# Graph attention layer followed by a top-2 routed mixture of experts

A Trainium2 kernel in raw Bass, and a series of changes to it. Each change is traced through the code, then its result is given.

The kernel handles one 128-row tile per `attend(i)` trip. With `E` = 8 and one of the `E * CHUNKS` weight chunks handled per tile, `T` is 32 and `NBATCH` is 8. For each tile DVE forms and masks the scores in `sc` and ACT applies the exponential. PE transposes four groups through `tp[0]` and `tp[1]`, ACT and DVE split the groups into `pt_hi`, `pt_lo` and `pt32`, and PE accumulates the attention product in `acc`. Every four tiles form a batch: ACT normalises it into one half of the eight-slot `rows` ring, PE, ACT and DVE route it through `xt_ps`, `xnt_b` and `rt_ps`, and Pool adds the gates and scatters each row twice to `rows_dram`; a second loop runs the experts on the scattered rows. Every engine has its own instruction stream, and only counted semaphores order them.

## The inputs

The reference program's inputs, by name, type and shape:

~~~text
x: float32 [4096, 256]
adj: float32 [4096, 4096]
L0_gnn_W: float32 [256, 256]
L0_gnn_a: float32 [512]
L0_ffn_Wr: float32 [256, 8]
L0_ffn_br: float32 [8]
L0_ffn_ln_g: float32 [8, 256]
L0_ffn_ln_b: float32 [8, 256]
L0_ffn_W1: float32 [8, 256, 1024]
L0_ffn_b1: float32 [8, 1024]
L0_ffn_W2: float32 [8, 1024, 256]
L0_ffn_b2: float32 [8, 256]
~~~

## The kernel

This version passes the check below. Parts that the changes do not touch are left out, as marked.

~~~python
from contextlib import ExitStack
import concourse.bass as bass
from concourse import mybir
ALU = mybir.AluOpType
ACT = mybir.ActivationFunctionType
F32 = mybir.dt.float32
F16 = mybir.dt.float16
BF16 = mybir.dt.bfloat16
U32 = mybir.dt.uint32
I32 = mybir.dt.int32
P = 128
SLOPE = 0.2
LN_EPS = 1e-5
MASKED = 1.0e15
LOSCALE = 1024.0
DUMP = 256
PSCALE = 1024.0
def build(nc, x, adj, gnn_w, gnn_a, w_r, b_r, ln_g, ln_b, w1, b1, w2, b2, out):
    N, D = x.shape
    E = w_r.shape[1]
    HID = w1.shape[2]
    T = N // P
    KD = D // P
    HC = HID // P
    G = 4
    GJ = T // G
    GW = GJ * P
    HALF = N // 2
    S = 2
    R = S * P
    REGION = N + R
    ROW = D + 4
    RB = 4
    NBATCH = T // RB
    RING = 2 * RB
    XRING = 6
    CHUNKS = 4
    CW = KD * HID // 2
    GS = G - 1
    TS = GS * GJ
    XC = 8
    TC = T // XC
    NB = 2 * N // R
    FT = NB + E - 1
    NSEG = 2 * E
    XR = 4
    assert D == 256 and HID == 1024 and E == 8 and CW == 1024 and T % 4 == 0 and NB % XR == 0
    rows_dram = nc.dram_tensor("rows_dram", [E * REGION, ROW], F32, kind="Internal").ap()
    wsplit_dram = nc.dram_tensor("wsplit_dram", [E * CHUNKS, P, 2 * CW], F16, kind="Internal").ap()
# ... lines 50 to 54 left out
    with ExitStack() as ctx:
        def sb(name, shape, dt, stack=ctx):
            return stack.enter_context(nc.sbuf_tensor(name, shape, dt))
        def sem(name):
            return ctx.enter_context(nc.semaphore(name))
        def row_like(buffer, start, width):
            return buffer[:, start:start + width]
        tp = [ctx.enter_context(nc.psum_tensor(f"tp{u}", [P, GW], F32)) for u in range(2)]
        acc = [ctx.enter_context(nc.psum_tensor(f"acc{u}", [P, 2 * D], F32)) for u in range(2)]
        xt_ps = ctx.enter_context(nc.psum_tensor("xt_ps", [P, 512], F32))
        rt_ps = ctx.enter_context(nc.psum_tensor("rt_ps", [P, 512], F32))
# ... lines 66 to 201 left out
        s_t = sem("p_transposed")
        s_hi = sem("p_hi_done")
        s_lo = sem("p_lo_done")
        s_av = sem("av_done")
        s_x1 = sem("x1_step")
# ... lines 207 to 209 left out
        s_xlp = sem("xl_t_in_psum")
        s_xlt = sem("xl_t_in_sbuf")
        s_nb = sem("row_shift_done")
        s_g2 = sem("logit_scale_done")
# ... lines 214 to 216 left out
        s_lgm = sem("logit_step")
        s_oh = sem("onehot_done")
        s_pos = sem("positions_done")
        s_slot = sem("slots_done")
        s_top2 = sem("router_step")
        s_next = sem("next_rows_step")
        s_sc = [sem(f"rows_scattered{r}") for r in range(RING)]
        s_xr = [sem(f"x_tile_loaded{r}") for r in range(XRING)]
        s_wf = [sem(f"w_chunk_loaded{q}") for q in range(CHUNKS)]
        s_wc = [sem(f"w_chunk_hi_loaded{q}") for q in range(CHUNKS)]
        s_wsp = sem("w_chunk_split")
        s_wst = [sem(f"w_chunk_stored{q}") for q in range(CHUNKS)]
        s_tab = sem("table_done")
        s_tail_in = sem("tail_rows_done")
# ... lines 231 to 252 left out
        def chain(eng, sem_, base):
            n = [0]
            def link(ins):
                n[0] += 1
                ins.then_inc(sem_, 1)
                eng.wait_ge(sem_, base + n[0])
            return link, n
        X1 = 4
        TOP = 4
        def halves(t):
            return S if not isinstance(t, int) or t < NB else 1
        def total(t, each):
            return each * S * t if not isinstance(t, int) or t <= NB else each * (S * NB + t - NB)
        def after(o, k, more):
            return XR * o + k + more, (k + more) % XR, o + (k + more) // XR
# ... lines 268 to 275 left out
        def apart(eng):
            eng.sem_inc(s_apart, 1)
        def within(i, first, last):
            return not isinstance(i, int) or first <= i <= last
        TO = T // 2
        def chunks(chunk):
            for c in range(XC + 1):
                chunk(c, c * TC)
        def in_batch(b):
            return 0 <= b < NBATCH
        def x_tile(i):
            return x_early[:, i, :] if i < T // 2 else x_rest[:, i - T // 2, :]
        @block.sync
        def _(sp):
# ... lines 290 to 297 left out
            def load_adj(i, h):
                sp.dma_start(adj_sb[:, h * HALF:(h + 1) * HALF], adj_tiles[i, :, h * HALF:(h + 1) * HALF]).then_inc(s_adj[h], 16)
            def load_w(e, q):
                src = w1_view[e, q] if q < 2 else w2_view[e, q - 2]
                dst = wf[q]
                if q >= 2:
                    dst = dst.rearrange("p (c d) -> p c d", d=D)
                sp.dma_start(dst, src).then_inc(s_wf[q], 16)
            def store_w(e, q):
                sp.wait_ge(s_wsp, CHUNKS * e + q + 1)
                sp.dma_start(wsplit_dram[CHUNKS * e + q], wsp[q][:, :]).then_inc(s_wst[q], 16)
            load_adj(0, 0)
            load_adj(0, 1)
            with nc.allow_non_contiguous_dma(reason="one column for each partition"):
                sp.dma_start(g_cols[:, :, :], ln_g.rearrange("e (k p) -> p e k", p=P)).then_inc(s_par2, 16)
                sp.dma_start(b_cols[:, :, :], ln_b.rearrange("e (k p) -> p e k", p=P)).then_inc(s_par2, 16)
                sp.dma_start(b1_cols[:, :, :], b1.rearrange("e (c p) -> p e c", p=P)).then_inc(s_par2, 16)
            sp.dma_start(w_r_sb[:, :, :], w_r.rearrange("(k p) e -> p k e", p=P)).then_inc(s_par2, 16)
            sp.dma_start(b_r_rep[:, :], b_r.rearrange("(o e) -> o e", o=1).broadcast_to([P, E])).then_inc(s_par2, 16)
            def store_x1(n):
                sp.wait_ge(s_x1, X1 * n + 3)
                sp.dma_start(out_view[:, n, :], x1[n % XRING][:, :]).then_inc(s_out, 16)
            def load_x1(n):
                if n >= XRING:
                    sp.wait_ge(s_row, n - XRING + 1)
                    sp.wait_ge(s_out, 16 * (n - XRING + 2))
                sp.dma_start(x1[n % XRING][:, :], x_view[:, n, :]).then_inc(s_xr[n % XRING], 16)
            def tile_step(i):
                e, q = i // CHUNKS, i % CHUNKS
                if i >= CHUNKS:
                    store_x1(i - CHUNKS)
                if i + 1 < T:
                    for h in range(2):
                        sp.wait_ge(s_mk[h], i + 1)
                        load_adj(i + 1, h)
                if e > 0:
                    store_w(e - 1, q)
                load_w(e, q)
                load_x1(i)
            sp.wait_ge(s_pc, 8)
            sp.dma_start(out[N:N + R, :].rearrange("(s p) d -> p s d", p=P),
                         zrow[:, 0:S * D].rearrange("p (s d) -> p s d", s=S)).then_inc(s_out, 16)
            sp.wait_ge(s_xnt_ps, T)
            for i in range(T):
                tile_step(i)
                if i == CHUNKS:
                    sp.dma_start(b2_rep[:, :], b2.rearrange("(o e) d -> o (e d)", o=1).broadcast_to([P, E * D])).then_inc(s_b2, 16)
            for q in range(CHUNKS):
                store_w(E - 1, q)
            def load_chunk(j):
                sp.dma_start(w_sb[:, j * 2 * CW:(j + 1) * 2 * CW], wsplit_dram[j]).then_inc(s_we[j // CHUNKS], 16)
            for h in range(2):
                sp.wait_ge(s_mk[h], T)
            for q in range(CHUNKS):
                sp.wait_ge(s_wst[q], 16 * E)
                load_chunk(q)
            sp.wait_ge(s_b, T)
# ... lines 355 to 358 left out
            sp.wait_ge(s_tail_in, 1)
            for k in range(0, E, 2):
                row = sp.value_load(tail_row[0:1, k:k + 1], min_val=0, max_val=E * REGION - R)
                sp.dma_start(rows_dram[bass.ds(row, R), :].rearrange("(s p) d -> p s d", p=P),
                             zrow[:, :].rearrange("p (s d) -> p s d", s=S)).then_inc(s_tail, 16)
            sp.wait_ge(s_tail, 16 * E)
            for r in range(RING):
                sp.wait_ge(s_sc[r], 32 * T // RING)
            sp.wait_ge(s_av, G * T)
            sp.wait_ge(s_tab, 1)
            for r in range(XR):
                sp.wait_ge(s_xs[r], 16)
            for e in range(E):
                sp.wait_ge(s_we[e], 16 * CHUNKS)
# ... lines 373 to 378 left out
        def _(pool):
# ... lines 380 to 408 left out
            def cast_w(e, q):
                if e > 0:
                    pool.wait_ge(s_wst[q], 16 * e)
                src = w1_view[e, q] if q < 2 else w2_view[e, q - 2]
                dst = wsp[q][:, 0:CW]
                if q >= 2:
                    dst = dst.rearrange("p (c d) -> p c d", d=D)
                pool.dma_start(dst, src).then_inc(s_wc[q], 16)
            def w_rest(e, q):
                pool.wait_ge(s_wf[q], 16 * e + 16)
                pool.wait_ge(s_wc[q], 16 * e + 16)
                pool.tensor_tensor(wf[q], wf[q], wsp[q][:, 0:CW], ALU.subtract).then_inc(s_wp, 1)
            def row_scales(b):
                m = mv[b % 2]
                r = rs[b % 2]
                pool.wait_ge(s_mv1, RB * b + RB)
                pool.tensor_scalar(va[:, 0:RB], m[:, :, 1], 1.0 + LN_EPS, LN_EPS * LN_EPS, ALU.mult, ALU.add).then_inc(s_ve, 1)
                pool.tensor_scalar(va[:, RB:2 * RB], m[:, :, 1], 1.0, LN_EPS, ALU.mult, ALU.add).then_inc(s_ve, 1)
                pool.wait_ge(s_ve, 2 * b + 2)
                pool.tensor_tensor(r[:, :], va[:, :], half_neg[:, 0:2 * RB], ALU.pow).then_inc(s_r1, 1)
                pool.wait_ge(s_r1, b + 1)
                pool.tensor_tensor(mr[:, :], m[:, :, 0], r[:, 0:RB], ALU.mult).then_inc(s_mr, 1)
                pool.tensor_tensor(gs[:, :], va[:, 0:RB], r[:, 0:RB], ALU.mult).then_inc(s_mr, 1)
                pool.wait_ge(s_mr, 2 * b + 1)
                pool.tensor_scalar(nb[b % 2][:, :], mr[:, :], -1.0, 0.0, ALU.mult, ALU.add).then_inc(s_nb, 1)
                pool.wait_ge(s_mr, 2 * b + 2)
                pool.tensor_tensor(g2[b % 2][:, :], gs[:, :], r[:, RB:2 * RB], ALU.mult).then_inc(s_g2, 1)
            def gates(b):
                at = RB * (b % 2)
                row = rows[:, at:at + RB, :]
                pool.wait_ge(s_ge, b + 1)
                pool.tensor_scalar(both[:, :], exp_gap[:, :], 1.0, 1.0, ALU.mult, ALU.add).then_inc(s_gt, 1)
                pool.tensor_copy(row[:, :, D], dest[:, RB * b:RB * b + RB]).then_inc(s_meta, 1)
                pool.wait_ge(s_gt, 4 * b + 1)
                pool.tensor_tensor(first[:, :], both[:, :], neg_one[:, :], ALU.pow).then_inc(s_gt, 1)
                pool.wait_ge(s_top2, TOP * b + 3)
                pool.tensor_scalar(row[:, :, D + 3], idxf[:, :, 0], 1.0, 1.0, ALU.mult, ALU.add).then_inc(s_meta, 1)
                pool.wait_ge(s_gt, 4 * b + 2)
                pool.tensor_tensor(row[:, :, D + 1], exp_gap[:, :], first[:, :], ALU.mult).then_inc(s_gt, 1)
                pool.wait_ge(s_gt, 4 * b + 3)
                pool.tensor_tensor(row[:, :, D + 2], first[:, :], row[:, :, D + 1], ALU.subtract).then_inc(s_gt, 1)
            def scatter_rows(b, k):
                pool.wait_ge(s_slot, b + 1)
                pool.wait_ge(s_meta, 2 * b + 2)
                pool.wait_ge(s_gt, 4 * b + 4)
                for c in range(2):
                    pool.indirect_dma_start(
                        out=rows_dram[:, :], out_offset=bass.IndirectOffsetOnAxis(ap=slot[b % 2][:, k, c:c + 1], axis=0),
                        in_=rows[:, RB * (b % 2) + k, :], in_offset=None).then_inc(s_sc[RB * (b % 2) + k], 16)
            def attend(i):
                b, q = i // RB - 2, i % RB
                if in_batch(b):
                    if q == 0:
                        gates(b)
                    scatter_rows(b, q)
                if q == 0 and in_batch(b + 1):
                    row_scales(b + 1)
                if i + 1 < T:
                    w_rest((i + 1) // CHUNKS, (i + 1) % CHUNKS)
                if i + 2 < T:
                    cast_w((i + 2) // CHUNKS, (i + 2) % CHUNKS)
            cast_w(0, 0)
            cast_w(0, 1)
            w_rest(0, 0)
            for i in range(T + RB):
                attend(i)
            gates(NBATCH - 1)
            for k in range(RB):
                scatter_rows(NBATCH - 1, k)
            for r in range(RING):
                pool.wait_ge(s_sc[r], 32 * T // RING)
            for q in range(CHUNKS):
                pool.wait_ge(s_wst[q], 16 * E)
            pool.wait_ge(s_av, G * T)
            pool.wait_ge(s_tab, 1)
            pool.iota(dump[:, :], [[P, S]], base=N, channel_multiplier=1,
                      allow_small_or_imprecise_dtypes=True).then_inc(s_du, 1)
# ... lines 486 to 508 left out
            def scatter_y(t, r):
# ... lines 510 to 514 left out
                for s in range(halves(t)):
                    pool.indirect_dma_start(
                        out=out[:, :], out_offset=bass.IndirectOffsetOnAxis(ap=yidx[r][:, s:s + 1], axis=0),
                        in_=y_sb[r % 2][:, s, :], in_offset=None, compute_op=ALU.add).then_inc(s_ysc, 16)
            def ffn(o, k):
                if within(XR * o + k, 0, FT - 3):
                    index(*after(o, k, 2))
                scatter_y(XR * o + k, k)
# ... lines 523 to 527 left out
        def _(pe):
# ... lines 529 to 549 left out
            def first_steps(c, start):
                for k in range(min(TC, T + 2 - start)):
                    first_step(start + k, k)
            def first_step(i, k):
                u = k % 2
                if within(i, 0, T - 1):
                    project_t(i, k)
                if isinstance(i, int) and i == 1:
                    pe.wait_ge(s_wa, 1)
                if within(i, 1, T):
                    project(i - 1, 1 - u)
            chunks(first_steps)
            def p_transpose(i, u, g):
                if g % 2 == 0:
                    pe.wait_ge(s_e[g // 2], i + 1)
                if g == 1:
                    if within(i, 1, T):
                        pe.wait_ge(s_hi, G * i)
                elif g > 1 or within(i, 1, T):
                    pe.wait_ge(s_lo, GS * i + max(g - 1, 0))
                for c in range(GJ):
                    m = pe.transpose(tp[g % 2][:, c * P:(c + 1) * P], sc[u][:, (GJ * g + c) * P:(GJ * g + c + 1) * P], ident[:, :])
                m.then_inc(s_t, 1)
            def av(i, u, g):
                o = acc[u][:, 0:D]
                if g < GS:
                    pe.wait_ge(s_lo, GS * i + g + 1)
                else:
                    pe.wait_ge(s_hi, G * i + G)
                if g == 0 and within(i, 2, T):
                    pe.wait_ge(s_x1, X1 * (i - 2) + 3)
                for c in range(GJ):
                    j = GJ * g + c
                    cols = slice(c * P, (c + 1) * P)
                    if g < GS:
                        pe.matmul(o, pt_hi[g][:, cols], wh[:, j, 0, :], start=(j == 0), stop=False)
                        pe.matmul(o, pt_hi[g][:, cols], wh[:, j, 1, :], start=False, stop=False)
                        m = pe.matmul(o, pt_lo[g][:, cols], wh[:, j, 0, :], start=False, stop=False)
                    else:
                        m = pe.matmul(o, pt32[:, cols], wh32[:, c, :], start=False, stop=(c == GJ - 1))
                m.then_inc(s_av, 1)
            def router_t(b, h):
                pe.wait_ge(s_row, RB * b + 2 * h + 2)
                for j in range(2):
                    for k in range(KD):
                        m = pe.transpose(xt_ps[:, (j * KD + k) * P:(j * KD + k + 1) * P],
                                         rows[:, RB * (b % 2) + 2 * h + j, k * P:(k + 1) * P], ident[:, :])
                m.then_inc(s_xlp, 1)
            def router_mm(b, h):
                pe.wait_ge(s_xlt, 2 * b + h + 1)
                if b > 0:
                    pe.wait_ge(s_slot, b)
                for j in range(2):
                    o = rt_ps[:, (2 * h + j) * E:(2 * h + j + 1) * E]
                    for k in range(KD):
                        m = pe.matmul(o, xnt_b[:, (j * KD + k) * P:(j * KD + k + 1) * P], w_r_sb[:, k, :], start=(k == 0),
                                      stop=(k == KD - 1))
                m.then_inc(s_lg, 1)
            def router_pos(b):
                pe.wait_ge(s_oh, b + 1)
                for k in range(RB):
                    o = rt_ps[:, 64 + k * E:64 + (k + 1) * E]
                    pe.matmul(o, tri[:, :], oh[:, k, :], start=True, stop=(k == 0))
                    for j in range(k):
                        pe.matmul(o, ones[:, :], oh[:, j, :], start=False, stop=(j == k - 1))
                for k in range(RB):
                    m = pe.matmul(rt_ps[:, 64 + RB * E:64 + RB * E + E], ones[:, :], oh[:, k, :], start=(k == 0), stop=(k == RB - 1))
                m.then_inc(s_pos, 1)
            def attend(i):
                u, b, q = i % 2, i // RB - 1, i % RB
                now = i < T
                if now:
                    p_transpose(i, u, 0)
                    p_transpose(i, u, 1)
                if 1 <= i <= T:
                    av(i - 1, 1 - u, 3)
                if in_batch(b) and q in (1, 2):
                    router_t(b, q - 1)
                if now:
                    av(i, u, 0)
                if in_batch(b) and q in (1, 2):
                    router_mm(b, q - 1)
                if in_batch(b) and q == 3:
                    router_pos(b)
                if now:
                    p_transpose(i, u, 2)
                    av(i, u, 1)
                    p_transpose(i, u, 3)
                    av(i, u, 2)
            pe.wait_ge(s_whl, T)
            for i in range(T + RB):
                attend(i)
            def ffn_t(t, r, o):
                pe.wait_ge(s_xs[r], 16 * o + 16)
                if within(t, 1, FT):
                    pe.wait_ge(s_xg, t)
                ns = halves(t)
                for k in range(KD):
                    for s in range(ns):
                        m = pe.transpose(xt_ps[:, (k * ns + s) * P:(k * ns + s + 1) * P], xs[r][:, s, k * P:(k + 1) * P],
                                         ident[:, :])
                m.then_inc(s_xtp, 1)
            def expert_of(t):
                return pe.value_load(table_e[0:1, bass.ds(t, 1)], min_val=0, max_val=E - 1)
            def up(t):
                e = expert_of(t)
                pe.wait_ge(s_wr, e * CHUNKS + CHUNKS)
                pe.wait_ge(s_xh, t + 1)
                rt = halves(t) * P
                for c in range(HC):
                    if c % (HC // 2) == 0 and within(t, 1, FT):
                        pe.wait_ge(s_ge1, 2 * t - 1 + c // (HC // 2))
                    o = tp[c // 4][:, (c % 4) * rt:(c % 4 + 1) * rt]
                    for k in range(KD):
                        at = e * (CHUNKS * 2 * CW) + k * 2 * CW + c * P
                        w_hi = w_sb[:, bass.ds(at, P)]
                        w_lo = w_sb[:, bass.ds(at + CW, P)]
                        cols = slice(k * rt, (k + 1) * rt)
                        pe.matmul(o, w_hi, x_hi[:, cols], start=(k == 0), stop=False)
                        pe.matmul(o, w_hi, x_lo[:, cols], start=False, stop=False)
                        m = pe.matmul(o, w_lo, x_down[:, cols], start=False, stop=(k == KD - 1))
                    if c % (HC // 2) == HC // 2 - 1:
                        m.then_inc(s_g1, 1)
# ... lines 673 to 683 left out
                                  start=(c == 0), stop=False, skip_group_check=True)
                    for s in range(ns):
                        m = pe.matmul(acc[s][:, 0:D], h_lo[u][:, (c * ns + s) * P:(c * ns + s + 1) * P], w_hi,
                                      start=False, stop=(c == HC - 1), skip_group_check=True)
                m.then_inc(s_down, 1)
            pe.wait_ge(s_tab, 1)
            for r in range(RING):
                pe.wait_ge(s_sc[r], 32 * T // RING)
            ffn_t(0, 0, 0)
            ffn_t(1, 1, 0)
            up(0)
            def ffn(o, k):
                t = XR * o + k
                if within(t, 0, FT - 2):
                    up(t + 1)
                if within(t, 0, FT - 3):
                    ffn_t(*after(o, k, 2))
                down(t, k % 2)
            tiles(pe, ffn)
        @block.scalar
        def _(act):
            def mask(n, u, h):
                act.wait_ge(s_adj[h], 16 * (n + 1))
                if within(n, 2, T):
                    act.wait_ge(s_b, n - 1)
                cols = slice(h * HALF, (h + 1) * HALF)
                act.activation(bias_sb[u][:, cols], adj_sb[:, cols], ACT.Relu, bias=big[:, 0:1], scale=-3.0e38).then_inc(s_mk[h], 1)
            def first_steps(c, start):
                if XC - 2 <= c < XC:
                    mask(0, 0, c - XC + 2)
                for k in range(min(TC, T + 2 - start)):
                    first_step(start + k, k % 2)
# ... lines 716 to 730 left out
            chunks(first_steps)
            def exps(n, u, h):
                if h == 0:
                    act.wait_ge(s_b, n + 1)
                cols = slice(h * HALF, (h + 1) * HALF)
                act.activation(sc[u][:, cols], sc[u][:, cols], ACT.Exp, bias=mn[u][:, 0:1], scale=-1.0,
                               accum_out=rsum[u][:, h:h + 1]).then_inc(s_e[h], 1)
            def p_hi(i, g):
                act.wait_ge(s_t, G * i + g + 1)
                if within(i, 1, T):
                    act.wait_ge(s_av, G * i + g - 3)
                dst = pt_hi[g] if g < GS else pt32
                act.activation(dst[:, :], tp[g % 2][:, :], ACT.Copy, scale=PSCALE).then_inc(s_hi, 1)
            def normalise(b, k):
                act.wait_ge(s_nb, b + 1)
                if b > 1:
                    act.wait_ge(s_sc[RB * (b % 2) + k], 32 * (b // 2))
                at = RB * (b % 2) + k
                act.activation(rows[:, at, 0:D], x1[(RB * b + k) % XRING][:, :], ACT.Identity, bias=nb[b % 2][:, k:k + 1],
                               scale=rs[b % 2][:, k:k + 1]).then_inc(s_row, 1)
            def gate_exp(b):
                act.wait_ge(s_top, b + 1)
                if b > 0:
                    act.wait_ge(s_gt, 4 * b)
                act.activation(exp_gap[:, :], gap_l[:, :], ACT.Exp).then_inc(s_ge, 1)
            def w_scaled(n):
                q = n % CHUNKS
                act.wait_ge(s_wp, n + 1)
                act.activation(wsp[q][:, CW:2 * CW], wf[q], ACT.Copy, scale=LOSCALE).then_inc(s_wsp, 1)
            def router(b, h):
                act.wait_ge(s_xlp, 2 * b + h + 1)
                if b + h > 0:
                    act.wait_ge(s_lg, 2 * b + h)
                act.activation(xnt_b[:, :], xt_ps[:, :], ACT.Copy).then_inc(s_xlt, 1)
            def attend(i):
                u, b, q = i % 2, i // RB - 1, i % RB
                now = i < T
                ahead = i + 2 < T
                if now:
                    p_hi(i, 0)
                    p_hi(i, 1)
                if ahead:
                    mask(i + 2, u, 0)
                if in_batch(b) and q in (1, 2):
                    router(b, q - 1)
                if in_batch(b) and q == 3:
                    gate_exp(b)
                if ahead:
                    mask(i + 2, u, 1)
                if now:
                    p_hi(i, 2)
                if i + 1 < T:
                    exps(i + 1, 1 - u, 0)
                if now:
                    p_hi(i, 3)
                if i + 1 < T:
                    exps(i + 1, 1 - u, 1)
                if now:
                    w_scaled(i)
                if in_batch(b) and q == 0:
                    for k in range(RB):
                        normalise(b, k)
            mask(1, 1, 0)
            mask(1, 1, 1)
            exps(0, 0, 0)
            exps(0, 0, 1)
            for i in range(T + RB):
                attend(i)
# ... lines 799 to 811 left out
            def expert_of(t):
                return act.value_load(table_e[0:1, bass.ds(t, 1)], min_val=0, max_val=E - 1)
# ... lines 814 to 823 left out
            def gelu(t, half):
                e = expert_of(t)
                act.wait_ge(s_g1, 2 * t + 1 + half)
                if half == 0 and within(t, 1, FT):
                    act.wait_ge(s_hh, t)
                rt = halves(t) * P
                for c in range(half * HC // 2, (half + 1) * HC // 2):
                    ins = act.activation(hf[:, c * rt:(c + 1) * rt], tp[half][:, (c % 4) * rt:(c % 4 + 1) * rt], ACT.Gelu,
                                         bias=b1_cols[:, bass.ds(e, 1), c])
                ins.then_inc(s_ge1, 1)
            act.wait_ge(s_tab, 1)
            for r in range(RING):
                act.wait_ge(s_sc[r], 32 * T // RING)
            for q in range(CHUNKS):
                act.wait_ge(s_wst[q], 16 * E)
            act.wait_ge(s_tail, 16 * E)
            act.wait_ge(s_av, G * T)
            for t in range(XR):
                load_x(t, t, 0)
# ... lines 843 to 858 left out
        def _(dve):
            link, n = chain(dve, s_ds, 0)
            link(dve.memset(big[:, :], MASKED))
            def project_a():
# ... lines 863 to 869 left out
                for k in range(KD):
                    ins = dve.tensor_scalar(wa_rep[:, k, :], ones[:, :], wcat[:, k, D + 1:D + 2], None, ALU.mult)
                ins.then_inc(s_wa, 1)
            def stats(i):
                dve.bn_stats(bst[:, i, :], x_tile(i)).then_inc(s_st, 1)
            def moments(c):
# ... lines 876 to 885 left out
                dve.wait_ge(s_mom, 3 * c + 3)
                dve.tensor_scalar(v, v, 1.0 / D, None, ALU.mult).then_inc(s_var, 1)
                dve.tensor_scalar(m, m, 0.5, None, ALU.mult).then_inc(s_mean, 1)
            def normalise(i, k):
                if within(i, TC, T):
                    dve.wait_ge(s_xnt_ps, i - TC + 1)
                dve.tensor_scalar(xn4[k][:, :], x_tile(i), mean[:, i:i + 1], rstd[:, i:i + 1],
                                  ALU.subtract, ALU.mult).then_inc(s_xn, 1)
# ... lines 894 to 931 left out
            dve.wait_ge(s_whl, T)
            dve.tensor_scalar(s_col8[:, :], s_col, SLOPE - 1.0, None, ALU.mult).then_inc(s_s8, 1)
            dve.wait_ge(s_s8, 1)
            dve.wait_ge(s_wh, T)
            dve.wait_ge(s_par2, 16 * 5)
            dve.wait_ge(s_tr, 2 * T)
            def scores(n, u, h):
                if within(n, 2, T):
                    dve.wait_ge(s_t, G * (n - 2) + 2 * h + 2)
                cols = slice(h * HALF, (h + 1) * HALF)
                dve.scalar_tensor_tensor(out=sc[u][:, cols], in0=t_row[:, cols], scalar=s_col8[:, bass.ds(n, 1)],
                                         in1=t2_row[:, cols], op0=ALU.add, op1=ALU.min).then_inc(s_c, 1)
            def masked(n, u):
                dve.wait_ge(s_c, 2 * n + 2)
                dve.wait_ge(s_dg, n + 1)
                apart(dve)
                dve.tensor_tensor_reduce(sc[u][:, :], sc[u][:, :], bias_sb[u][:, :], 1.0, 3.0e38,
                                         ALU.add, ALU.min, mn[u][:, 0:1]).then_inc(s_b, 1)
            def diagonal(n, u):
                for h in range(2):
                    dve.wait_ge(s_mk[h], n + 1)
                diag = bias_sb[u][:, n * P:(n + 1) * P]
                dve.tensor_tensor(diag, diag, off_diag[:, :], ALU.mult).then_inc(s_dg, 1)
            def p_lo(i, g):
                dve.wait_ge(s_hi, G * i + g + 1)
                dve.scalar_tensor_tensor(out=pt_lo[g][:, :], in0=tp[g % 2][:, :], scalar=PSCALE, in1=pt_hi[g][:, :],
                                         op0=ALU.mult, op1=ALU.subtract).then_inc(s_lo, 1)
            def row_sum(n, u):
                dve.wait_ge(s_e[1], n + 1)
                dve.tensor_scalar(rinv[:, 0:1], rsum[u][:, 0:1], rsum[u][:, 1:2], PSCALE, ALU.add, ALU.mult).then_inc(s_x1, 1)
            def row_reciprocal(n):
                dve.wait_ge(s_x1, X1 * n + 1)
                dve.reciprocal(rinv[:, 1:2], rinv[:, 0:1]).then_inc(s_x1, 1)
            def add_attention(n, u):
                x = x1[n % XRING]
                dve.wait_ge(s_av, G * n + G)
                dve.wait_ge(s_x1, X1 * n + 2)
                dve.wait_ge(s_xr[n % XRING], 16 * (n // XRING + 1))
                dve.scalar_tensor_tensor(out=x[:, :], in0=acc[u][:, 0:D], scalar=rinv[:, 1:2], in1=x[:, :],
                                         op0=ALU.mult, op1=ALU.add).then_inc(s_x1, 1)
            def stats1(n):
                dve.wait_ge(s_x1, X1 * n + 3)
                dve.bn_stats(bs1[:, :], x1[n % XRING][:, :]).then_inc(s_x1, 1)
            def moments1(n):
                b = n // RB
                dve.wait_ge(s_x1, X1 * n + 4)
                if b > 1:
                    dve.wait_ge(s_nb, b - 1)
                dve.bn_aggr(mv[b % 2][:, n % RB, :], bs1[:, :]).then_inc(s_mv1, 1)
            def each(col, width):
                return col.rearrange("p (k a) -> p k a", a=1).broadcast_to([P, RB, width])
            def every(row):
                return row.rearrange("p (a e) -> p a e", a=1).broadcast_to([P, RB, E])
            def logits(b):
                dve.wait_ge(s_lg, 2 * b + 2)
                dve.wait_ge(s_g2, b + 1)
                dve.tensor_tensor(lg[:, :, :], rt_ps[:, 0:RB * E].rearrange("p (k e) -> p k e", e=E), each(g2[b % 2][:, :], E),
                                  ALU.mult).then_inc(s_lgm, 1)
                dve.wait_ge(s_lgm, 2 * b + 1)
                dve.tensor_tensor(lg[:, :, :], lg[:, :, :], every(b_r_rep[:, :]), ALU.add).then_inc(s_lgm, 1)
            def largest(b):
                dve.wait_ge(s_lgm, 2 * b + 2)
                for k in range(RB):
                    ins = dve.max(top8[:, k, :], lg[:, k, :])
                ins.then_inc(s_top2, 1)
            def experts(b):
                dve.wait_ge(s_top2, TOP * b + 1)
                for k in range(RB):
                    ins = dve.max_index(idx8[:, k, :], top8[:, k, :], lg[:, k, :])
                ins.then_inc(s_top2, 1)
            def keep_top(b):
                if b > 0:
                    dve.wait_ge(s_ge, b)
                    dve.wait_ge(s_meta, 2 * b)
                dve.tensor_tensor(gap_l[:, :], top8[:, :, 1], top8[:, :, 0], ALU.subtract).then_inc(s_top, 1)
                dve.wait_ge(s_top2, TOP * b + 2)
                dve.tensor_copy(idxf[:, :, :], idx8[:, :, 0:2]).then_inc(s_top2, 1)
            def one_hots(b):
                dve.wait_ge(s_top2, TOP * b + 3)
                dve.tensor_tensor(oh1[:, :, :], every(iota_e[:, :]), idxf[:, :, 0:1].broadcast_to([P, RB, E]), ALU.is_equal)
                dve.tensor_tensor(oh2[:, :, :], every(iota_e[:, :]), idxf[:, :, 1:2].broadcast_to([P, RB, E]),
                                  ALU.is_equal).then_inc(s_top2, 1)
                dve.wait_ge(s_top2, TOP * b + 4)
                dve.tensor_tensor(oh[:, :, :], oh1[:, :, :], oh2[:, :, :], ALU.add).then_inc(s_oh, 1)
            def choose_rows(b):
                dve.wait_ge(s_pos, b + 1)
                dve.tensor_tensor(posb[:, :, :], rt_ps[:, 64:64 + RB * E].rearrange("p (k e) -> p k e", e=E), every(count[:, :]),
                                  ALU.add).then_inc(s_next, 1)
                dve.wait_ge(s_next, 3 * b + 1)
                dve.tensor_tensor(count[:, :], rt_ps[:, 64 + RB * E:64 + RB * E + E], count[:, :], ALU.add)
                dve.tensor_tensor(junk[0][:, :, :], oh1[:, :, :], posb[:, :, :], ALU.mult)
                dve.tensor_tensor(junk[1][:, :, :], oh2[:, :, :], posb[:, :, :], ALU.mult).then_inc(s_next, 1)
                dve.wait_ge(s_next, 3 * b + 2)
                for c in range(2):
                    ins = dve.tensor_reduce(slotf[:, :, c], junk[c][:, :, :], mybir.AxisListType.X, ALU.add)
                ins.then_inc(s_next, 1)
                dve.wait_ge(s_next, 3 * b + 3)
                if b > 1:
                    for k in range(RB):
                        dve.wait_ge(s_sc[RB * (b % 2) + k], 32 * (b // 2))
                dve.tensor_copy(slot[b % 2][:, :, :], slotf[:, :, :]).then_inc(s_slot, 1)
            def attend(i):
                u = i % 2
                v = 1 - u
                now, ahead, behind = i < T, i + 1 < T, 1 <= i <= T
                b, q = i // RB - 1, i % RB
                here = in_batch(b)
                if behind:
                    row_sum(i - 1, v)
                if ahead:
                    diagonal(i + 1, v)
                if behind:
                    row_reciprocal(i - 1)
                if now:
                    p_lo(i, 0)
                    p_lo(i, 1)
                if ahead:
                    masked(i + 1, v)
                if behind:
                    add_attention(i - 1, v)
                    stats1(i - 1)
                if here and q == 2:
                    logits(b)
                if behind:
                    moments1(i - 1)
                if here and q == 2:
                    largest(b)
                if now:
                    p_lo(i, 2)
                if here and q == 2:
                    experts(b)
                if i + 2 < T:
                    scores(i + 2, u, 0)
                if here and q == 2:
                    keep_top(b)
                    one_hots(b)
                if here and q == 3:
                    choose_rows(b)
                if i + 2 < T:
                    scores(i + 2, u, 1)
            diagonal(0, 0)
            for h in range(2):
                scores(0, 0, h)
            masked(0, 0)
            for h in range(2):
                scores(1, 1, h)
            for i in range(T + RB):
                attend(i)
            dve.wait_ge(s_slot, NBATCH)
            dve.tensor_copy(tail_row[0:1, :], count[0:1, :]).then_inc(s_tail_in, 1)
            dve.wait_ge(s_t, G * T)
            link, n = chain(dve, s_ds, base)
            cnt, half, pair_n, odd, all_odd, end2, twice = (small[0:1, k * E:(k + 1) * E] for k in range(7))
            size, cum, one, jump_n = (small[0:1, (8 + 2 * k) * E:(10 + 2 * k) * E] for k in range(4))
            as_int = twice.bitcast(I32)
# ... lines 1087 to 1094 left out
            link(dve.tensor_tensor(odd[:, E - 1:E], odd[:, E - 1:E], all_odd[:, 0:1], ALU.subtract))
            dve.tensor_scalar(size[:, 0:E], pair_n, 2.0, None, ALU.mult)
            dve.tensor_copy(size[:, E:NSEG], odd)
            link(dve.memset(one, 1.0))
# ... lines 1099 to 1102 left out
            dve.tensor_tensor(end2[:, E - 1:E], pair_n[:, 0:1], cnt[:, 0:1], ALU.bypass)
            link(dve.tensor_scalar(end2[:, 0:E - 1], end2[:, 0:E - 1], float(R), None, ALU.mult))
            link(dve.tensor_tensor(jump_n[:, E:NSEG - 1], jump_n[:, E:NSEG - 1], end2[:, 0:E - 1], ALU.add))
            link(dve.tensor_scalar(end2[:, E - 1:E], end2[:, E - 1:E], float(R), -float(E * REGION), ALU.mult, ALU.add))
# ... lines 1107 to 1109 left out
            pairs = cum[:, E - 1:E]
            dve.tensor_scalar(place[:, 0:NB], iota_t[:, 0:NB], 2.0, None, ALU.mult)
            link(dve.tensor_scalar(end2[:, 0:1], pairs, float(2 * NB), None, ALU.min))
            link(dve.tensor_scalar(late[:, 0:NB], place[:, 0:NB], pairs, 1024.0, ALU.is_ge, ALU.mult))
            link(dve.tensor_tensor(place[:, 0:NB], place[:, 0:NB], late[:, 0:NB], ALU.add))
            link(dve.tensor_scalar(place[:, NB:FT], iota_t[:, 0:FT - NB], end2[:, 0:1], None, ALU.add))
            place_of = place.rearrange("o (a t) -> o a t", a=1).broadcast_to([1, NSEG, FT])
            cum_of = cum.rearrange("o (e a) -> o e a", a=1).broadcast_to([1, NSEG, FT])
# ... lines 1118 to 1124 left out
            link(dve.scalar_tensor_tensor(out=row, in0=place, scalar=float(P), in1=row, op0=ALU.mult, op1=ALU.add))
            link(dve.tensor_scalar(past, row, -1.0, count[0:1, E - 1:E], ALU.mult, ALU.add))
            link(dve.tensor_tensor(past, past, ended[:, NSEG - 1, :], ALU.mult))
            link(dve.tensor_tensor(row, row, past, ALU.add))
            dve.wait_ge(s_te, 1)
            dve.tensor_copy(table_row[0:1, :], row).then_inc(s_tab, 1)
            for r in range(RING):
                dve.wait_ge(s_sc[r], 32 * T // RING)
            for q in range(CHUNKS):
                dve.wait_ge(s_wst[q], 16 * E)
            def split_x(t):
                dve.wait_ge(s_xg, t + 1)
                if within(t, 1, FT):
                    dve.wait_ge(s_g1, 2 * t)
                cols = slice(0, halves(t) * KD * P)
                dve.tensor_copy(x_hi[:, cols], xg[:, cols]).then_inc(s_xc, 1)
                dve.tensor_scalar(x_down[:, cols], xg[:, cols], 1.0 / LOSCALE, None, ALU.mult).then_inc(s_xc, 1)
                dve.wait_ge(s_xc, 2 * t + 2)
                dve.tensor_tensor(x_lo[:, cols], xg[:, cols], x_hi[:, cols], ALU.subtract).then_inc(s_xh, 1)
# ... lines 1144 to 1151 left out
            def result(t, r):
# ... lines 1153 to 1166 left out
                for s in range(ns):
                    ins = dve.tensor_scalar(y[:, s, :], y[:, s, :], weight[r][:, s:s + 1], None, ALU.mult)
                ins.then_inc(s_y, 1)
            dve.wait_ge(s_b2, 16)
# ... lines 1171 to 1173 left out
            def ffn(o, k):
                t = XR * o + k
                if within(t, 0, FT - 3):
                    split_x(t + 2)
                if within(t, 0, FT - 2):
                    split_h(t + 1, (k + 1) % 2)
                result(t, k)
            tiles(dve, ffn)
_INS = ["x", "adj", "L0_gnn_W", "L0_gnn_a", "L0_ffn_Wr", "L0_ffn_br", "L0_ffn_ln_g", "L0_ffn_ln_b",
        "L0_ffn_W1", "L0_ffn_b1", "L0_ffn_W2", "L0_ffn_b2"]
def kernel(**inputs):
# ... lines 1185 to 1190 left out
    for name in _INS:
        a = _np.ascontiguousarray(inputs[name])
        arrays[f"in_{name}"] = a
        args.append(nc.dram_tensor(f"in_{name}", a.shape, _mybir.dt.from_np(a.dtype), kind="ExternalInput").ap())
    n, d = inputs["x"].shape
    args.append(nc.dram_tensor("out_0", (n + DUMP, d), _mybir.dt.float32, kind="ExternalOutput").ap())
# ... lines 1197 to 1200 left out
~~~

## The check

Each version is built for the chip and then run in the instruction-level simulator with its race detector on. The run must end, and the outputs must be finite and agree with the reference within bounds. A version can fail by a data race (a PSUM bank conflict among them), a semaphore race, a deadlock, NaN or inf, wrong values, a read of memory that it has not written, or a refusal by the build. The simulator fills memory that was never written with NaN and refuses most reads of bytes that still belong to an earlier tile.

## Change 1, to the kernel above

~~~diff
--- before.py
+++ after.py
@@ -562,11 +562,12 @@
             def p_transpose(i, u, g):
                 if g % 2 == 0:
                     pe.wait_ge(s_e[g // 2], i + 1)
-                if g == 1:
-                    if within(i, 1, T):
-                        pe.wait_ge(s_hi, G * i)
-                elif g > 1 or within(i, 1, T):
-                    pe.wait_ge(s_lo, GS * i + max(g - 1, 0))
+                if g == 0 and i > 0:
+                    pe.wait_ge(s_lo, GS * i)
+                if g == 1 and i > 0:
+                    pe.wait_ge(s_hi, G * i)
+                if g > 1:
+                    pe.wait_ge(s_lo, GS * i + g - 1)
                 for c in range(GJ):
                     m = pe.transpose(tp[g % 2][:, c * P:(c + 1) * P], sc[u][:, (GJ * g + c) * P:(GJ * g + c + 1) * P], ident[:, :])
                 m.then_inc(s_t, 1)
@@ -590,6 +591,8 @@
                 m.then_inc(s_av, 1)
             def router_t(b, h):
                 pe.wait_ge(s_row, RB * b + 2 * h + 2)
+                if b + h > 0:
+                    pe.wait_ge(s_xlt, 2 * b + h)
                 for j in range(2):
                     for k in range(KD):
                         m = pe.transpose(xt_ps[:, (j * KD + k) * P:(j * KD + k + 1) * P],
~~~

The waits on `s_lo` and `s_hi` in `p_transpose` are rewritten as separate conditions on `g`, and `router_t` gains a wait on `s_xlt` for every router half after the first. Two things are to be checked: whether each `tp[g % 2]` is overwritten only after `p_hi` and `p_lo` have read its previous contents, and whether the `s_xlt` count awaited is reached without any later PE instruction.

`p_transpose` runs only under `if now:` with a Python `i`, so `i > 0` picks the same calls as `within(i, 1, T)` did. `p_hi(i, g)` brings `s_hi` to `4 * i + g + 1`. `p_lo(i, g)`, called for `g` 0 to 2, waits for that count and brings `s_lo` to `3 * i + g + 1`. For `g` 0, `tp[0]` holds `(i - 1, 2)`, and `GS * i` is the count of `p_lo(i - 1, 2)`. For `g` 1, `tp[1]` holds `(i - 1, 3)`, read by `p_hi` alone, at `G * i`. For `g` 2 and 3 the old contents are `(i, g - 2)`, whose `p_lo` makes `3 * i + g - 1`. Each overwrite follows its reads.

`router(b, h)` brings `s_xlt` to `2 * b + h + 1`, so `2 * b + h` counts the preceding half's copy. That copy needs `s_xlp` at `2 * b + h` and `s_lg` at `2 * b + h - 1`, both posted by earlier PE instructions. The preceding half's `router_mm`, earlier in PE's stream, already waits for the same `s_xlt` count, so the new wait closes no circle.

Verdict: it passes the check.

Result: the version passed the check.

## Change 2, on top of change 1

~~~diff
--- before.py
+++ after.py
@@ -303,9 +303,9 @@
                 if q >= 2:
                     dst = dst.rearrange("p (c d) -> p c d", d=D)
                 sp.dma_start(dst, src).then_inc(s_wf[q], 16)
-            def store_w(e, q):
-                sp.wait_ge(s_wsp, CHUNKS * e + q + 1)
-                sp.dma_start(wsplit_dram[CHUNKS * e + q], wsp[q][:, :]).then_inc(s_wst[q], 16)
+            def store_w(j):
+                sp.wait_ge(s_wsp, j + 1)
+                sp.dma_start(wsplit_dram[j], wsp[j % CHUNKS][:, :]).then_inc(s_wst[j % CHUNKS], 16)
             load_adj(0, 0)
             load_adj(0, 1)
             with nc.allow_non_contiguous_dma(reason="one column for each partition"):
@@ -330,8 +330,8 @@
                     for h in range(2):
                         sp.wait_ge(s_mk[h], i + 1)
                         load_adj(i + 1, h)
-                if e > 0:
-                    store_w(e - 1, q)
+                if i >= 3:
+                    store_w(i - 3)
                 load_w(e, q)
                 load_x1(i)
             sp.wait_ge(s_pc, 8)
@@ -342,8 +342,8 @@
                 tile_step(i)
                 if i == CHUNKS:
                     sp.dma_start(b2_rep[:, :], b2.rearrange("(o e) d -> o (e d)", o=1).broadcast_to([P, E * D])).then_inc(s_b2, 16)
-            for q in range(CHUNKS):
-                store_w(E - 1, q)
+            for j in range(T - 3, T):
+                store_w(j)
             def load_chunk(j):
                 sp.dma_start(w_sb[:, j * 2 * CW:(j + 1) * 2 * CW], wsplit_dram[j]).then_inc(s_we[j // CHUNKS], 16)
             for h in range(2):
@@ -470,7 +470,7 @@
             cast_w(0, 0)
             cast_w(0, 1)
             w_rest(0, 0)
-            for i in range(T + RB):
+            for i in range(T + RB + 1):
                 attend(i)
             gates(NBATCH - 1)
             for k in range(RB):
@@ -625,20 +625,23 @@
                     p_transpose(i, u, 0)
                     p_transpose(i, u, 1)
                 if 1 <= i <= T:
+                    av(i - 1, 1 - u, 2)
                     av(i - 1, 1 - u, 3)
-                if in_batch(b) and q in (1, 2):
-                    router_t(b, q - 1)
+                if in_batch(b) and q == 2:
+                    router_t(b, 0)
                 if now:
+                    p_transpose(i, u, 2)
                     av(i, u, 0)
-                if in_batch(b) and q in (1, 2):
-                    router_mm(b, q - 1)
+                if in_batch(b) and q == 2:
+                    router_mm(b, 0)
+                    router_t(b, 1)
                 if in_batch(b) and q == 3:
                     router_pos(b)
                 if now:
-                    p_transpose(i, u, 2)
+                    p_transpose(i, u, 3)
                     av(i, u, 1)
-                    p_transpose(i, u, 3)
-                    av(i, u, 2)
+                if in_batch(b) and q == 2:
+                    router_mm(b, 1)
             pe.wait_ge(s_whl, T)
             for i in range(T + RB):
                 attend(i)
@@ -774,25 +777,25 @@
                     p_hi(i, 1)
                 if ahead:
                     mask(i + 2, u, 0)
-                if in_batch(b) and q in (1, 2):
-                    router(b, q - 1)
+                if i + 1 < T:
+                    exps(i + 1, 1 - u, 0)
+                    exps(i + 1, 1 - u, 1)
+                if in_batch(b) and q == 1:
+                    for k in range(RB):
+                        normalise(b, k)
+                if in_batch(b) and q == 2:
+                    router(b, 0)
+                if now:
+                    p_hi(i, 2)
+                    w_scaled(i)
+                if ahead:
+                    mask(i + 2, u, 1)
+                if in_batch(b) and q == 2:
+                    router(b, 1)
+                if now:
+                    p_hi(i, 3)
                 if in_batch(b) and q == 3:
                     gate_exp(b)
-                if ahead:
-                    mask(i + 2, u, 1)
-                if now:
-                    p_hi(i, 2)
-                if i + 1 < T:
-                    exps(i + 1, 1 - u, 0)
-                if now:
-                    p_hi(i, 3)
-                if i + 1 < T:
-                    exps(i + 1, 1 - u, 1)
-                if now:
-                    w_scaled(i)
-                if in_batch(b) and q == 0:
-                    for k in range(RB):
-                        normalise(b, k)
             mask(1, 1, 0)
             mask(1, 1, 1)
             exps(0, 0, 0)
@@ -1039,37 +1042,39 @@
                 now, ahead, behind = i < T, i + 1 < T, 1 <= i <= T
                 b, q = i // RB - 1, i % RB
                 here = in_batch(b)
+                if ahead:
+                    diagonal(i + 1, v)
                 if behind:
                     row_sum(i - 1, v)
                 if ahead:
-                    diagonal(i + 1, v)
+                    masked(i + 1, v)
                 if behind:
                     row_reciprocal(i - 1)
                 if now:
                     p_lo(i, 0)
+                if here and q == 3:
+                    logits(b)
+                if now:
                     p_lo(i, 1)
-                if ahead:
-                    masked(i + 1, v)
+                if here and q == 3:
+                    largest(b)
+                if i + 2 < T:
+                    scores(i + 2, u, 0)
+                if here and q == 3:
+                    experts(b)
                 if behind:
                     add_attention(i - 1, v)
+                if here and q == 3:
+                    keep_top(b)
+                    one_hots(b)
+                if behind:
                     stats1(i - 1)
-                if here and q == 2:
-                    logits(b)
+                if q == 0 and in_batch(b - 1):
+                    choose_rows(b - 1)
                 if behind:
                     moments1(i - 1)
-                if here and q == 2:
-                    largest(b)
                 if now:
                     p_lo(i, 2)
-                if here and q == 2:
-                    experts(b)
-                if i + 2 < T:
-                    scores(i + 2, u, 0)
-                if here and q == 2:
-                    keep_top(b)
-                    one_hots(b)
-                if here and q == 3:
-                    choose_rows(b)
                 if i + 2 < T:
                     scores(i + 2, u, 1)
             diagonal(0, 0)
@@ -1080,6 +1085,7 @@
                 scores(1, 1, h)
             for i in range(T + RB):
                 attend(i)
+            choose_rows(NBATCH - 1)
             dve.wait_ge(s_slot, NBATCH)
             dve.tensor_copy(tail_row[0:1, :], count[0:1, :]).then_inc(s_tail_in, 1)
             dve.wait_ge(s_t, G * T)
~~~

Weight stores, attention products, exponentials and router steps move to different points of the loops on SP, PE, ACT and DVE, and Pool's `attend` loop runs one iteration longer. Two things are to be checked: whether `pt_hi[2]` and `pt_lo[2]` keep tile `i - 1`'s values until the deferred `av(i - 1, 1 - u, 2)` has read them, and whether Pool runs `gates` and `scatter_rows` exactly once per batch and row.

`av(i, u, g)` still raises `s_av` to `4 * i + g + 1`, in order. `p_hi(i, 2)` waits for `4 * i - 1`, the count of the deferred `av(i - 1, 1 - u, 2)`, before it writes `pt_hi[2]`. `p_lo(i, 2)` writes `pt_lo[2]` after `s_hi` shows that `p_hi`. PE places the product before `p_transpose(i, u, 2)`, so both buffers keep their values and the wait can be met.

Pool still computes `b, q = i // RB - 2, i % RB`. With 36 trips the last, `i` = 35, gave batch 6, row 3. Trip `i` = 36 gives batch 7, row 0, so `gates(7)` and `scatter_rows(7, 0)` run in the loop, and the lines after it run batch 7 again.

The first scatter starts two DMAs reading `rows` slot 4. The second `gates(7)` waits only for `s_ge` at 8, already met, then its `pool.tensor_copy(row[:, :, D], ...)` writes slots 4 to 7. The last waits on `s_sc[4]` ordered before it, in `normalise(7, 0)` and then `choose_rows(7)`, ask for `32 * (7 // 2)` = 96, which excludes both DMAs. Both runs copy the same `dest` slice, so the fault is ordering; still, that write races with those reads.

Verdict: it fails with a data race.

Result: the version failed with a data race.

~~~text
RaceCondition: Single-core race (core 0)
WRITE(rows) without proper synchronization with prior op READ(rows) that updates rows_scattered4 to 128, but this WRITE only waited on rows_scattered4 >= 96. The prior op is SDMA packets on SWDGE queue 0 (qPoolDynamic) engines 0,1,2,3,4,5,6,7,8,9,10,11,12,13,14,15 (#89 on engine 0).
Prior Instruction I-1220 :  PL DMACopy out=[dt.float32@rows_dram_set:[[260, 34816], [1, 260]]] in=[dt.float32@rows_set+1040:[[2080, 128], [1, 260]], dt.uint32@slot1_set+1:[[8, 128], [1, 1]], R[Pool_last_index_1218]] queue=qPoolDynamic mode=Copy oob_is_err=True cce_op=AluOpType.bypass single_packet=False ant_dge_precooked=False  update:S[rows_scattered4]+=16
[cut]
~~~

## Change 3, on top of change 1

~~~diff
--- before.py
+++ after.py
@@ -303,9 +303,9 @@
                 if q >= 2:
                     dst = dst.rearrange("p (c d) -> p c d", d=D)
                 sp.dma_start(dst, src).then_inc(s_wf[q], 16)
-            def store_w(e, q):
-                sp.wait_ge(s_wsp, CHUNKS * e + q + 1)
-                sp.dma_start(wsplit_dram[CHUNKS * e + q], wsp[q][:, :]).then_inc(s_wst[q], 16)
+            def store_w(j):
+                sp.wait_ge(s_wsp, j + 1)
+                sp.dma_start(wsplit_dram[j], wsp[j % CHUNKS][:, :]).then_inc(s_wst[j % CHUNKS], 16)
             load_adj(0, 0)
             load_adj(0, 1)
             with nc.allow_non_contiguous_dma(reason="one column for each partition"):
@@ -330,8 +330,8 @@
                     for h in range(2):
                         sp.wait_ge(s_mk[h], i + 1)
                         load_adj(i + 1, h)
-                if e > 0:
-                    store_w(e - 1, q)
+                if i >= 3:
+                    store_w(i - 3)
                 load_w(e, q)
                 load_x1(i)
             sp.wait_ge(s_pc, 8)
@@ -342,8 +342,8 @@
                 tile_step(i)
                 if i == CHUNKS:
                     sp.dma_start(b2_rep[:, :], b2.rearrange("(o e) d -> o (e d)", o=1).broadcast_to([P, E * D])).then_inc(s_b2, 16)
-            for q in range(CHUNKS):
-                store_w(E - 1, q)
+            for j in range(T - 3, T):
+                store_w(j)
             def load_chunk(j):
                 sp.dma_start(w_sb[:, j * 2 * CW:(j + 1) * 2 * CW], wsplit_dram[j]).then_inc(s_we[j // CHUNKS], 16)
             for h in range(2):
@@ -456,21 +456,21 @@
                         out=rows_dram[:, :], out_offset=bass.IndirectOffsetOnAxis(ap=slot[b % 2][:, k, c:c + 1], axis=0),
                         in_=rows[:, RB * (b % 2) + k, :], in_offset=None).then_inc(s_sc[RB * (b % 2) + k], 16)
             def attend(i):
-                b, q = i // RB - 2, i % RB
+                b, q = (i - 1) // RB - 2, (i - 1) % RB
                 if in_batch(b):
                     if q == 0:
                         gates(b)
                     scatter_rows(b, q)
-                if q == 0 and in_batch(b + 1):
-                    row_scales(b + 1)
                 if i + 1 < T:
                     w_rest((i + 1) // CHUNKS, (i + 1) % CHUNKS)
+                if i % RB == 0 and in_batch(i // RB - 1):
+                    row_scales(i // RB - 1)
                 if i + 2 < T:
                     cast_w((i + 2) // CHUNKS, (i + 2) % CHUNKS)
             cast_w(0, 0)
             cast_w(0, 1)
             w_rest(0, 0)
-            for i in range(T + RB):
+            for i in range(T + RB + 1):
                 attend(i)
             gates(NBATCH - 1)
             for k in range(RB):
@@ -625,20 +625,23 @@
                     p_transpose(i, u, 0)
                     p_transpose(i, u, 1)
                 if 1 <= i <= T:
+                    av(i - 1, 1 - u, 2)
                     av(i - 1, 1 - u, 3)
-                if in_batch(b) and q in (1, 2):
-                    router_t(b, q - 1)
+                if in_batch(b) and q == 1:
+                    router_t(b, 0)
                 if now:
+                    p_transpose(i, u, 2)
                     av(i, u, 0)
-                if in_batch(b) and q in (1, 2):
-                    router_mm(b, q - 1)
+                if in_batch(b) and q == 1:
+                    router_mm(b, 0)
+                    router_t(b, 1)
                 if in_batch(b) and q == 3:
                     router_pos(b)
                 if now:
-                    p_transpose(i, u, 2)
+                    p_transpose(i, u, 3)
                     av(i, u, 1)
-                    p_transpose(i, u, 3)
-                    av(i, u, 2)
+                if in_batch(b) and q == 1:
+                    router_mm(b, 1)
             pe.wait_ge(s_whl, T)
             for i in range(T + RB):
                 attend(i)
@@ -774,22 +777,22 @@
                     p_hi(i, 1)
                 if ahead:
                     mask(i + 2, u, 0)
-                if in_batch(b) and q in (1, 2):
-                    router(b, q - 1)
+                if i + 1 < T:
+                    exps(i + 1, 1 - u, 0)
+                    exps(i + 1, 1 - u, 1)
+                if in_batch(b) and q == 1:
+                    router(b, 0)
+                if now:
+                    p_hi(i, 2)
+                    w_scaled(i)
+                if ahead:
+                    mask(i + 2, u, 1)
+                if in_batch(b) and q == 1:
+                    router(b, 1)
                 if in_batch(b) and q == 3:
                     gate_exp(b)
-                if ahead:
-                    mask(i + 2, u, 1)
-                if now:
-                    p_hi(i, 2)
-                if i + 1 < T:
-                    exps(i + 1, 1 - u, 0)
                 if now:
                     p_hi(i, 3)
-                if i + 1 < T:
-                    exps(i + 1, 1 - u, 1)
-                if now:
-                    w_scaled(i)
                 if in_batch(b) and q == 0:
                     for k in range(RB):
                         normalise(b, k)
@@ -1039,6 +1042,8 @@
                 now, ahead, behind = i < T, i + 1 < T, 1 <= i <= T
                 b, q = i // RB - 1, i % RB
                 here = in_batch(b)
+                if ahead:
+                    diagonal(i + 1, v)
                 if behind:
                     row_sum(i - 1, v)
                 if ahead:
@@ -1066,10 +1071,20 @@
                 if i + 2 < T:
                     scores(i + 2, u, 0)
                 if here and q == 2:
+                    experts(b)
+                if behind:
+                    add_attention(i - 1, v)
+                if here and q == 3:
                     keep_top(b)
                     one_hots(b)
-                if here and q == 3:
-                    choose_rows(b)
+                if behind:
+                    stats1(i - 1)
+                if q == 0 and in_batch(b - 1):
+                    choose_rows(b - 1)
+                if behind:
+                    moments1(i - 1)
+                if now:
+                    p_lo(i, 2)
                 if i + 2 < T:
                     scores(i + 2, u, 1)
             diagonal(0, 0)
@@ -1080,6 +1095,7 @@
                 scores(1, 1, h)
             for i in range(T + RB):
                 attend(i)
+            choose_rows(NBATCH - 1)
             dve.wait_ge(s_slot, NBATCH)
             dve.tensor_copy(tail_row[0:1, :], count[0:1, :]).then_inc(s_tail_in, 1)
             dve.wait_ge(s_t, G * T)
~~~

Weight stores, Pool's gates and scatters, attention products, exponentials and router steps are rescheduled, and calls are inserted in the vector engine's `attend`. Two things are to be checked: whether the `q == 1` exchange through `xt_ps`, `xnt_b` and `rt_ps` completes without a circular wait, and whether `diagonal`, `add_attention`, `stats1`, `moments1`, `p_lo` and `experts` run as often as the counts on their semaphores assume.

At `q == 1`, PE runs `router_t(b, 0)`, `router_mm(b, 0)`, `router_t(b, 1)`, `router_mm(b, 1)`; ACT runs `router(b, 0)`, `p_hi(i, 2)`, `router(b, 1)`, `p_hi(i, 3)`. `router(b, 0)` needs the first transpose and, for `b` above 0, `s_lg` at 2b, posted in the previous batch. `router_mm(b, 0)` needs that copy and `s_slot` at `b`, from `choose_rows(b - 1)` one trip earlier. `p_transpose(i, u, 2)` precedes it. `router(b, 1)` needs `s_xlp` 2b + 2 and `s_lg` 2b + 1, both posted before PE waits for that copy. The exchange has no circle.

DVE's `attend` now calls `diagonal(i + 1, v)` at the top and, as already printed, after `row_sum`. In `attend(0)` `behind` is false, so two `diagonal(1, 1)` calls stand back to back. Each updates `diag` in place and waits only for `s_mk[h]` at 2; neither waits on `s_dg`. The Trainium skill's page "VectorE: DVE Perf Modes" says the drain does not make a same-engine read-after-write safe, so the second multiply's read of `bias_sb[1]` races with the first's write.

The other five calls are doubled too: `s_x1` gains 6 per tile against `X1 = 4`, and attention is added twice. Those duplicates come later in the stream.

Verdict: it fails with a data race.

Result: the version failed with a data race.

~~~text
RaceCondition: Single-core race (core 0)
READ(bias_sb1) without proper synchronization with prior op WRITE(bias_sb1) which is DVE instruction #196, but this READ is only synchronized with DVE instructions through #191.
Prior Instruction I-17339 : DVE TensorTensor wait:S[mask_half_done1]>=2 out=[dt.bfloat16@bias_sb1_set+128:[[4096, 128], [1, 128]]] in=[dt.bfloat16@bias_sb1_set+128:[[4096, 128], [1, 128]], dt.bfloat16@off_diag_set:[[128, 128], [1, 128]]] op=AluOpType.mult  update:S[diagonal_unmasked]++1
Current Instruction I-17342 : DVE TensorTensor wait:S[mask_half_done1]>=2 out=[dt.bfloat16@bias_sb1_set+128:[[4096, 128], [1, 128]]] in=[dt.bfloat16@bias_sb1_set+128:[[4096, 128], [1, 128]], dt.bfloat16@off_diag_set:[[128, 128], [1, 128]]] op=AluOpType.mult  update:S[diagonal_unmasked]++1
~~~

## Change 4, to the kernel above

~~~diff
--- before.py
+++ after.py
@@ -590,6 +590,8 @@
                 m.then_inc(s_av, 1)
             def router_t(b, h):
                 pe.wait_ge(s_row, RB * b + 2 * h + 2)
+                if b + h > 0:
+                    pe.wait_ge(s_xlt, 2 * b + h)
                 for j in range(2):
                     for k in range(KD):
                         m = pe.transpose(xt_ps[:, (j * KD + k) * P:(j * KD + k + 1) * P],
~~~

Before its transposes into `xt_ps`, `router_t` now also waits on `s_xlt` for `2 * b + h`, except at the very first call. Two things are to be checked: whether that count covers the scalar engine's copy of the preceding half out of `xt_ps`, and whether `router` can raise `s_xlt` that far without any PE instruction placed after the wait.

`router_t` writes `xt_ps`, and `act.activation(xnt_b[:, :], xt_ps[:, :], ACT.Copy).then_inc(s_xlt, 1)` reads all of it, once per half. ACT calls `router` for half 0 and then half 1 of each batch, so `router(b, h)` brings `s_xlt` to `2 * b + h + 1`. The half before `(b, h)` is therefore counted at `2 * b + h`: 1 for `(0, 1)`, 2 for `(1, 0)`, 15 for `(7, 1)`. The call `(0, 0)` has no router half before it. The awaited count covers exactly the copy whose source is about to be overwritten.

That preceding `router` waits for `s_xlp` at `2 * b + h`, posted by the preceding `router_t`, and, unless it is the first, for `s_lg` at `2 * b + h - 1`, posted by an earlier `router_mm`. Between two consecutive `router_t` calls PE runs the preceding half's `router_mm`, which itself waits for `s_xlt` at `2 * b + h`. PE can reach the new wait only after that count has been seen. The line therefore depends on nothing placed after it and adds no circle.

Verdict: it passes the check.

Result: the version passed the check.
